# A change to a kernel

A Trainium2 kernel in raw Bass for eight cores. Each change is traced through the code before it is run; then its result is given, and at the end why.

## The inputs

From the reference program:

~~~python
kernel_name = 'mk_vit_tower_postln_d1_tok_img256_r4_b70ae5'
~~~

The reference program's inputs, by name, type and shape, before any split over the cores:

~~~text
x: float32 [128, 64, 64, 3]
L0_tok_fc0_w: float32 [3, 32]
L0_tok_fc0_b: float32 [32]
L0_tok_sw0: float32 [32, 32, 20, 20]
L0_tok_cw0: float32 [32, 32]
L0_tok_cb0: float32 [32]
L0_tok_sw1: float32 [32, 32, 20, 20]
L0_tok_cw1: float32 [32, 32]
L0_tok_cb1: float32 [32]
L0_tok_sw2: float32 [32, 32, 20, 20]
L0_tok_cw2: float32 [32, 32]
L0_tok_cb2: float32 [32]
L0_tok_sw3: float32 [32, 32, 20, 20]
L0_tok_cw3: float32 [32, 32]
L0_tok_cb3: float32 [32]
L0_tok_fc1_w: float32 [32, 64]
L0_tok_fc1_b: float32 [64]
L0_tok_fc2_w: float32 [64, 1]
L0_tok_fc2_b: float32 [1]
L0_attn_Wk: float32 [64, 64]
L0_attn_Wv: float32 [64, 64]
L0_attn_Wr: float32 [64, 64]
L0_attn_Wo: float32 [64, 64]
L0_attn_Wk_ffn: float32 [64, 256]
L0_attn_Wv_ffn: float32 [256, 64]
L0_attn_Wr_ffn: float32 [64, 64]
L0_attn_g1: float32 [64]
L0_attn_b1: float32 [64]
L0_attn_g2: float32 [64]
L0_attn_b2: float32 [64]
L0_attn_spatial_decay: float32 [64]
L0_attn_spatial_first: float32 [64]
L0_ffn_W1: float32 [64, 256]
L0_ffn_b1: float32 [256]
L0_ffn_Wg: float32 [256, 8]
L0_ffn_bg: float32 [8]
L0_ffn_Wd: float32 [8, 256, 64]
L0_ffn_bd: float32 [8, 64]
~~~

## The kernel

This version passes the check below. Parts that the changes do not touch are left out, as marked.

~~~python
from contextlib import ExitStack
import numpy as np
import concourse.bass as bass
from concourse import mybir
F32 = mybir.dt.float32
ALU = mybir.AluOpType
ACT = mybir.ActivationFunctionType
AX = mybir.AxisListType
B, HW, CH, MODES, LAYERS = 128, 64, 32, 20, 4
G = 16
CORES = B // G
PAIRS, QUADS = G // 2, G // 4
J = 4
OCTS = PAIRS // J
OCT = 2 * HW * HW
KR = 2 * MODES
HID, E = 256, 8
T64, CT = HW, HW
TOK, TILES = G * HW // 2, G * HW // 128
TAIL_W = (("ident", 128), ("wk", 128), ("wv", 128), ("wr", 128), ("wo", 128), ("wr_f", 128), ("wk_f", 2 * HID), ("w1", 2 * HID),
          ("wv_f", 2 * CT), ("wg", 2 * E), ("wd", 2 * E * CT), ("b1m", 2), ("bd", TOK), ("bg", TILES * E), ("rank", TILES * E),
          ("g1", 1), ("b1", 1), ("g2", 1), ("b2", 1), ("decay", 1), ("first", 1), ("eps", 1))
TAIL_WORDS = sum(words for name, words in TAIL_W)
NEG = -1e38
FC2_COLS = 15 + 32
FC = 128 + FC2_COLS
W_MODES = list(range(0, MODES, 2)) + list(range(1, MODES, 2))
def dft_tables():
# ... lines 29 to 36 left out
    for i in range(2):
        over_h[i, :, 0, 0], over_h[i, :, 0, 1] = cos, -sin
        over_h[i, :, 1, 0], over_h[i, :, 1, 1] = sin, cos
        rows = back_h[64 * i:64 * i + KR].reshape(4, 2, 5, 2, 2, 4, 8)
        c6, s6 = (a.T.reshape(4, 5, 4, 2, 8).transpose(0, 1, 3, 2, 4) for a in (cos, sin))
        rows[:, 0, :, :, 0], rows[:, 1, :, :, 0] = c6, -s6
        rows[:, 0, :, :, 1], rows[:, 1, :, :, 1] = s6, c6
        back_w[64 * i:64 * i + MODES, i], back_w[64 * i + 32:64 * i + 32 + MODES, i] = (twice * cos.T)[W_MODES], (-twice * sin.T)[W_MODES]
    for i in range(J):
        for odd in range(2):
            over_w[i, :, odd, 0, :, i // 2, i % 2], over_w[i, :, odd, 1, :, i // 2, i % 2] = cos[:32, odd::2], -sin[:32, odd::2]
    return {"t_over_w": over_w.reshape(128, J * KR), "t_over_h": over_h.reshape(128, 2 * KR),
# ... lines 49 to 51 left out
            "t_bias": np.concatenate([np.eye(128), np.tile(np.arange(128) % CH == 24, (128, 1))], axis=1)}
def build(nc, t, out):
    with ExitStack() as ctx:
        def sem(name):
            return ctx.enter_context(nc.semaphore(name))
        MODE_WORDS = CH // 2 * KR * G + 2 * 5 * MODES * CH
        fc0_w = ctx.enter_context(nc.sbuf_tensor("fc0_parts", [128, 256], F32))[:, :]
        WORDS = 53208 - 256 - MODE_WORDS
        arena = ctx.enter_context(nc.sbuf_tensor("arena", [128, WORDS], F32))
        with nc.sbuf_tensor("modes", [128, MODE_WORDS], F32) as modes:
            pass
        parts = ctx.enter_context(nc.sbuf_tensor("parts", [128, MODE_WORDS], F32))
        ps = ctx.enter_context(nc.psum_tensor("ps", [128, 8, 512], F32))
        top = [0]
        def take(n):
            top[0] += n
            assert top[0] <= WORDS, top
            return arena[:, top[0] - n:top[0]]
# ... lines 70 to 75 left out
        TW = 4096
        T = [take(TW), take(TW)]
        XT = take(4096)
        GEL = ([T[i // 4][:, 1024 * (i % 4):1024 * (i % 4) + 1024] for i in range(8)]
# ... lines 80 to 82 left out
        Z = arena[:, top[0] - 8192:top[0]]
        Y = modes[:, 0:CH // 2 * KR * G]
        VW = MODES * CH
        V = [T[0][:, VW * g:VW * g + VW] for g in range(5)] + [Y[:, 8192 + VW * g:8192 + VW * g + VW] for g in range(3)]
        ZS = [Y[:, 0:8192], Z]
        SW = 5 * 8 * CH
        stage = take(SW)
        SF = 5 * MODES * CH
        S = modes[:, MODE_WORDS - 2 * SF:MODE_WORDS - SF]
        W = [take(8 * 128) for a in range(5)] + [T[1][:, a * 1024:(a + 1) * 1024] for a in range(4)] + [T[0][:, 2560:3584]]
        W_ALL = arena[:, top[0] - 5 * 1024:top[0]]
# ... lines 94 to 97 left out
        XQ = MODE_WORDS - SF
# ... lines 99 to 103 left out
        SLOTS = 4
# ... lines 105 to 108 left out
        NCONST = 4
        consts, biases_loaded, quads_loaded, layer_w = (sem(n) for n in ("consts", "biases_loaded", "quads_loaded", "layer_w"))
        gated = sem("gated")
        xin_loaded = [sem(f"xin_loaded{i}") for i in range(SLOTS)]
        fc0_loaded, fc0_summed, fc0_negated, bias_sb, bias_ps, ones_loaded = (
            sem(n) for n in ("fc0_loaded", "fc0_summed", "fc0_negated", "bias_sb", "bias_ps", "ones_loaded"))
        xq_ready, fold0_ps, x0_ps, x0_dve, idle_ready = (sem(n) for n in ("xq_ready", "fold0_ps", "x0_ps", "x0_dve", "idle_ready"))
        x_ready = sem("x_ready")
        halves_sb, halves_dve, t_sb, y_ps, y_sb = (sem(n) for n in ("halves_sb", "halves_dve", "t_sb", "y_ps", "y_sb"))
        f2_ps, xt_sb = sem("f2_ps"), sem("xt_sb")
        staged, w_spread, a_spread = [sem(f"staged{i}") for i in range(3)], sem("w_spread"), sem("a_spread")
        mix_ps, s_sb = sem("mix_ps"), sem("s_sb")
        v_loaded, v_first = [sem(f"v_loaded{i}") for i in range(PAIRS)], sem("v_first")
        z_ps, z_dve, o_ps = sem("z_ps"), sem("z_dve"), sem("o_ps")
        fc_loaded = sem("fc_loaded")
        fc1_ps, g_sb, fc2_ps, ht_sb = (sem(n) for n in ("fc1_ps", "g_sb", "fc2_ps", "ht_sb"))
        tp_ps, c_ps = sem("tp_ps"), sem("c_ps")
        tail_loaded, stored, dve_step, var_in, std_in = (sem(n) for n in ("tail_loaded", "stored", "dve_step", "var_in", "std_in"))
        ln_in, hT_sb, kvr_ps, y_in, wo_ps = sem("ln_in"), sem("hT_sb"), sem("kvr_ps"), sem("y_in"), sem("wo_ps")
        kf_ps, r2_ps, relu_sb, kk_sb, vf_ps = sem("kf_ps"), sem("r2_ps"), sem("relu_sb"), sem("kk_sb"), sem("vf_ps")
        w1_ps, hid_sb, hid_lo_sb, wd_split, lg_ps = (sem(n) for n in ("w1_ps", "hid_sb", "hid_lo_sb", "wd_split", "lg_ps"))
        prod_sb, ex_ps, gates_in, gT_ps, gT_sb = sem("prod_sb"), sem("ex_ps"), sem("gates_in"), sem("gT_ps"), sem("gT_sb")
        bd_ps, bd_sb, v_in, sig_sb, scan_in = sem("bd_ps"), sem("bd_sb"), sem("v_in"), sem("sig_sb"), sem("scan_in")
        top_in, past_in, p_in, exp_sb, logits_in = sem("top_in"), sem("past_in"), sem("p_in"), sem("exp_sb"), sem("logits_in")
        centred, summed, prod_act, new_v_in = sem("centred"), sem("summed"), sem("prod_act"), sem("new_v_in")
        pool_y, x1_in, hx_in, out_ready = sem("pool_y"), sem("x1_in"), sem("hx_in"), sem("out_ready")
        block = ctx.enter_context(nc.Block())
        def bank(i):
            return ps[:, i, :]
        Y_RING, F2_PAIRS, S_RING, Z_PAIRS = (4, 5, 6, 7), (0, 2), (4, 5, 6, 7), (4, 6)
        OUT_PAIRS, LAST_PAIRS = (0, 2) * 6 + (4, 6, 0, 2), (0, 2) * 8
        UNITS = ((0, 0, 0), (0, 1, 0), (0, 2, 0), (0, 0, 1), (0, 3, 0), (0, 1, 1), (1, 0, 0), (0, 2, 1),
                 (1, 1, 0), (0, 3, 1), (1, 2, 0), (1, 0, 1), (1, 3, 0), (1, 1, 1), (1, 2, 1), (1, 3, 1))
        HID_RING, EX_RING, TP_BANKS = (0, 1, 2, 4), (3, 5, 6), ((0, 7), (6, 0), (6, 0))
        WARM_FIRST, WARM_SECOND = 3, 4
        WARM = (4, 0, 11, 3, 1, 4, 1, 1)
        FC_ORDER = tuple(range(0, 12, 2)) + tuple(range(1, 12, 2)) + tuple(range(12, 32))
        FC1_PAIRS, FC2_BANK = (4, 6) * 3 + (0, 2) + (4, 6, 2) * 8, 0
        def fc_block(n):
            return G * (n % 2) + n // 2
        def r(ap):
            return ap.bitcast(mybir.dt.float32r)
        def out_pair(l, n):
            return (LAST_PAIRS if l == LAYERS - 1 else OUT_PAIRS)[n]
        def bank8(i):
            return ps[:, i, :].rearrange("p (h w) -> p h w", h=8)
        def load_x(eng):
            for s in range(SLOTS):
                src = t["x"][s // 2, :, 2048 * (s % 2):2048 * (s % 2) + 2048].rearrange("p (q f) -> q p f", q=4)
                eng.dma_start(xq[:, 512 * s:512 * s + 512], src).then_inc(xin_loaded[s], 16)
        def x0_half(s, i, half):
            h0 = 32 * (s % 2) + 16 * half
            return x[:, s // 2 * OCT:(s // 2 + 1) * OCT].rearrange("p (h i w) -> p i h w", h=HW, i=2)[:, i, h0:h0 + 16, :]
        def x0_psum(g, half):
            b = X0_BANKS[g] + 2 * half
            return ps[:, b:b + 2, :].rearrange("p b (h w) -> p (b h) w", w=HW)
        def xcols(c, i):
            o, k = divmod(c, 8)
            return x[:, o * OCT:(o + 1) * OCT].rearrange("p (h i w) -> p i h w", h=HW, i=2)[:, i, 8 * k:8 * k + 8, :]
        ACT_SPREADS = {7: 4, 12: 6}
        POOL_SPREADS = {n: i + 1 for i, n in enumerate(n for n in range(15) if n not in ACT_SPREADS)}
        def x_rows(l, u, hh):
            last = max(n for n, (o, k, i) in enumerate(UNITS) if (o, i) == divmod(u, 2) and k // 2 == hh)
            return (l - 1) * 32 + 24 + 2 * (last + 1)
        FOLDS = [(u, hh) for u in range(2) for hh in range(2)] + [(u, hh) for hh in range(2) for u in (2, 3)]
        TURNS = (0, 1, 2, 3, 4, 6, 5, 7)
        DVE_FOLDS = (12, 13)
        def half_sums(eng, ops, l, q, done):
            e, odd = l * 16 + q, q % 2
            u, hh = FOLDS[q // 2]
            if q >= 6:
                eng.wait_ge(t_sb, l * 16 + 2 * TURNS.index((q - 6) // 2) + q % 2 + 1)
            else:
                eng.wait_ge(t_sb, l * 16)
            eng.wait_ge(x_ready, x_rows(l, u, hh))
            src = x[:, u // 2 * OCT:(u // 2 + 1) * OCT].rearrange(
                "p (h i v w) -> p i v h w", h=HW, i=2, v=2)[:, u % 2, :, 32 * hh:32 * hh + 32, :]
            ops.tensor_tensor(halves[e % 6].rearrange("p (h w) -> p h w", w=32), src[:, 0], src[:, 1],
                              ALU.subtract if odd else ALU.add).then_inc(done, 1)
        def spread(n, by_act=False):
            tt, a = divmod(n, 5)
            Q = 4 if tt < 2 else 2
# ... lines 191 to 200 left out
        def s_part(s, tt, a):
            return s[:, a * 640:a * 640 + 640].rearrange("p (o y) -> p o y", o=CH)[:, :, 8 * tt:min(8 * tt + 8, MODES)]
        def z_pair(n):
            return Z_PAIRS[n % 2]
        def z_turn(n):
            g, oh = divmod(n, 2)
            j0 = 4 * (g // 2 % 2) + g % 2
            dst = ZS[g // 4].rearrange("p (h j o e) -> p j o h e", h=16, j=8, e=2)
            return dst[:, j0:j0 + 3:2, 16 * oh:16 * oh + 16], ps[:, z_pair(n):z_pair(n) + 2, :]
        def load_v(eng, g, c0=0, c1=VW, loaded=None, sides=(0, 1)):
            for kk in sides:
                p0 = 4 * (g // 2) + 2 * kk + g % 2
                src = S[p0:p0 + 113:16, :].rearrange("p (a f) -> p a f", a=5)[:, :, c0:c1]
                eng.dma_start(V[g][64 * kk:64 * kk + KR, c0:c1], src).then_inc(loaded or v_loaded[g], 16)
        tail_w = W_ALL[:, 0:TAIL_WORDS]
        c0, cut = 0, {}
        for name, words in TAIL_W:
            cut[name] = tail_w[:, c0:c0 + words]
            c0 += words
        bufs = [x[:, TOK * i:TOK * i + TOK] for i in range(2 * G)]
        (dev, hT, decay_t, v_sb, r_sb, top_now, carry_e, new_e, past_e, now_e,
         past_p, now_v, den, x1, hx, r2_sb, vf_sb, moe, res) = bufs[:19]
        new_v = moe
        kk, hid = x[:, 19 * TOK:23 * TOK], x[:, 23 * TOK:27 * TOK]
        o_all, q_all, p_all = (x[:, 27 * TOK + (TOK + 8) * i:27 * TOK + (TOK + 8) * i + TOK + 1] for i in range(3))
        hid_hi, hid_lo, wd_hi, wd_lo = (parts[:, i:i + n] for i, n in ((0, 2048), (2048, 2048), (MODE_WORDS - SF, 1024), (MODE_WORDS - SF + 1024, 1024)))
        PROD, POOL_SUMS = (E + 1) * CT, TILES - 2
        ACT_PRODUCTS = (3, 6)
        prod = [Z[:, PROD * k:PROD * k + PROD] for k in range(TILES)]
        prod_all = Z[:, 0:PROD * TILES]
        stats = [Z[:, PROD * TILES + 64 * i:PROD * TILES + 64 * i + 64] for i in range(9)]
        bn, mv, rstd = stats[0][:, 0:6 * TILES], stats[1][:, 0:2 * TILES], stats[2][:, 0:TILES]
        lg, gate, pmax, psum_e = stats[3], stats[4], stats[5][:, 0:TILES], stats[6][:, 0:TILES]
        spare, exps = stats[7], stats[8]
        gT = Z[:, PROD * TILES + 640:PROD * TILES + 768]
        def starts(ap):
            return ap.rearrange("p (q t) -> p q t", t=T64)[:, :, 0:1]
        def by_row(ap):
            return ap.rearrange("p (m h) -> p h m", h=4)
        def by_tile(ap):
            return ap.rearrange("p (h m) -> p h m", h=4)
        def part(ap, h):
            return ap[:, 128 * h:128 * h + 128]
        def products(n):
            acts = len([m for m in ACT_PRODUCTS if m <= n])
            return (prod_act, acts) if n in ACT_PRODUCTS else (prod_sb, n + 1 - acts)
        def gated_tile(n):
            return 2 * (n % 4) + n // 4
        def tail_tensor(pe):
            mm = nc.tensor.matmul
            def keep_warm(n):
                for _ in range(n):
                    mm(bank(3), cut["ident"], cut["wd"][:, 0:TOK], start=True, stop=True)
            def turn(i, src):
                for h in range(4):
                    pe.wait_ge(ln_in, 2 * i + h // 2 + 1)
                    ins = nc.tensor.transpose(part(bank(TP_BANKS[i][h // 2]), h % 2), part(src, h), cut["ident"])
                    if h % 2:
                        ins.then_inc(tp_ps, 1)
            def hidden(w, filled):
                for i in range(2):
                    for m in range(2):
                        c = HID * i + 128 * m
                        mm(bank(HID_RING[2 * i + m]), cut[w][:, c:c + 128], hT, start=True, stop=True).then_inc(filled, 1)
            pe.wait_ge(tail_loaded, 16)
            keep_warm(WARM[0])
            turn(0, dev)
            keep_warm(WARM[1])
            pe.wait_ge(hT_sb, 2)
            for b, w in ((1, "wk"), (2, "wv"), (4, "wr")):
                mm(bank(b), cut[w], hT, start=True, stop=True).then_inc(kvr_ps, 1)
            keep_warm(WARM[2])
            pe.wait_ge(y_in, 1)
            for h in range(4):
                mm(part(bank(5), h), by_row(past_p)[:, h], cut["wo"], start=True, stop=True).then_inc(wo_ps, 1)
            keep_warm(WARM[3])
            turn(1, dev)
            keep_warm(WARM[4])
            pe.wait_ge(hT_sb, 4)
            hidden("wk_f", kf_ps)
            for h in range(4):
                mm(part(bank(7), h), part(hT, h), cut["wr_f"], start=True, stop=True).then_inc(r2_ps, 1)
            for i in range(2):
                pe.wait_ge(kk_sb, 2 * i + 2)
                for h in range(4):
                    for m in range(2):
                        c = 64 * (2 * h + i)
                        f = TOK * (2 * i + m)
                        ins = mm(bank(5)[:, c:c + 64], part(kk[:, f:f + TOK], h), cut["wv_f"][:, 64 * m:64 * m + 64],
                                 start=m == 0, stop=m == 1)
            ins.then_inc(vf_ps, 1)
            keep_warm(WARM[5])
            turn(2, dev)
            keep_warm(WARM[6])
            pe.wait_ge(hT_sb, 6)
            hidden("w1", w1_ps)
            keep_warm(WARM[7])
            for i in range(2):
                pe.wait_ge(hid_sb, 2 * i + 2)
                for h in range(4):
                    for m in range(2):
                        k, f = 2 * h + i, TOK * (2 * i + m)
                        ins = mm(bank(7)[:, E * k:E * k + E], part(hid[:, f:f + TOK], h), cut["wg"][:, E * m:E * m + E],
                                 start=m == 0, stop=m == 1)
            ins.then_inc(lg_ps, 1)
            pe.wait_ge(wd_split, 4)
            for n in range(TILES):
                i, h = divmod(n, 4)
                pe.wait_ge(hid_lo_sb, 2 * i + 2)
                if n >= 3:
                    pe.wait_ge(*products(n - 3))
                o = bank(EX_RING[n % 3])
                for m in range(2):
                    f, w = TOK * (2 * i + m), slice(TOK * m, TOK * m + TOK)
                    hi, lo = (r(part(a[:, f:f + TOK], h)) for a in (hid_hi, hid_lo))
                    mm(o, hi, r(wd_hi[:, w]), start=m == 0, stop=False)
                    mm(o, hi, r(wd_lo[:, w]), start=False, stop=False)
                    ins = mm(o, lo, r(wd_hi[:, w]), start=False, stop=m == 1)
                ins.then_inc(ex_ps, 1)
                if n == 1:
                    pe.wait_ge(gates_in, 1)
                    nc.tensor.transpose(bank(0)[0:64, 0:128], gate, cut["ident"]).then_inc(gT_ps, 1)
                    mm(bank(1), cut["ident"], dev, start=True, stop=False)
                    pe.wait_ge(gT_sb, 1)
                    mm(bank(1), gT[0:64, :], cut["bd"][0:64, :], start=False, stop=True).then_inc(bd_ps, 1)
        def tail_scalar(act):
            tables = [0]
            def table(f):
                nc.scalar.activation(spare[:, tables[0]:tables[0] + 1], cut["eps"], f)
                tables[0] += 1
            def norm(i):
                act.wait_ge(var_in, i + 1)
                nc.scalar.activation(rstd, mv.rearrange("p (k s) -> p k s", s=2)[:, :, 1], ACT.Sqrt,
                                     bias=cut["eps"]).then_inc(std_in, 1)
            def turned(i, dst, gain=1.0, bias=0.0):
                for k in range(2):
                    act.wait_ge(tp_ps, 2 * i + k + 1)
                    src = bank(TP_BANKS[i][k])[:, 0:256].rearrange("p (h m) -> p h m", h=2)
                    nc.scalar.activation(dst[:, 2 * k:2 * k + 2], src, ACT.Identity, scale=gain, bias=bias).then_inc(hT_sb, 1)
            act.wait_ge(tail_loaded, 16)
            table(ACT.Sqrt)
            norm(0)
            table(ACT.Exp)
            turned(0, by_row(hT), cut["g1"], cut["b1"])
            act.wait_ge(kvr_ps, 2)
            nc.scalar.activation(v_sb, bank(2), ACT.Identity).then_inc(v_in, 1)
            for i, ap in enumerate((carry_e, new_e, now_e)):
                act.wait_ge(scan_in, i + 1)
                nc.scalar.activation(ap, ap, ACT.Exp).then_inc(exp_sb, 1)
            act.wait_ge(past_in, 1)
            nc.scalar.activation(past_e, past_e, ACT.Exp).then_inc(exp_sb, 1)
# ... lines 352 to 355 left out
            table(ACT.Sigmoid)
            turned(1, by_tile(hT), cut["g2"], cut["b2"])
            for f in range(4):
                act.wait_ge(kf_ps, f + 1)
                nc.scalar.activation(kk[:, TOK * f:TOK * f + TOK], bank(HID_RING[f]), ACT.Relu).then_inc(relu_sb, 1)
            act.wait_ge(r2_ps, 4)
            nc.scalar.activation(r2_sb, bank(7), ACT.Sigmoid).then_inc(sig_sb, 1)
# ... lines 363 to 366 left out
            for f in range(4):
                act.wait_ge(w1_ps, f + 1)
                nc.scalar.activation(hid[:, TOK * f:TOK * f + TOK], bank(HID_RING[f]), ACT.Gelu,
                                     bias=cut["b1m"][:, f % 2:f % 2 + 1]).then_inc(hid_sb, 1)
            table(ACT.Exp)
            act.wait_ge(logits_in, 1)
            nc.scalar.activation(exps, lg, ACT.Exp).then_inc(exp_sb, 1)
            table(ACT.Sqrt)
            act.wait_ge(bd_ps, 1)
            nc.scalar.activation(prod_all.rearrange("p (k e c) -> p k e c", k=TILES, c=CT)[:, :, 0],
                                 bank(1).rearrange("p (k c) -> p k c", c=CT), ACT.Identity).then_inc(bd_sb, 1)
            for n in ACT_PRODUCTS:
                k = gated_tile(n)
                act.wait_ge(ex_ps, n + 1)
                act.wait_ge(gates_in, 1)
                for e in range(E):
                    ins = nc.scalar.mul(prod[k][:, CT * (e + 1):CT * (e + 2)], bank(EX_RING[n % 3])[:, CT * e:CT * e + CT],
                                        gate[:, E * k + e:E * k + e + 1])
                ins.then_inc(prod_act, 1)
            norm(3)
        def tail_gpsimd(pool):
            pool.wait_ge(tail_loaded, 16)
            pool.wait_ge(o_ps, LAYERS * 32)
            for m in range(2):
                w = slice(TOK * m, TOK * m + TOK)
                nc.gpsimd.tensor_tensor(r(wd_hi[:, w]), cut["wd"][:, w], zero.to_broadcast([128, TOK]),
                                        ALU.add).then_inc(wd_split, 1)
                pool.wait_ge(wd_split, 2 * m + 1)
                nc.gpsimd.tensor_tensor(r(wd_lo[:, w]), cut["wd"][:, w], wd_hi[:, w], ALU.subtract).then_inc(wd_split, 1)
            pool.wait_ge(v_in, 1)
            pool.wait_ge(exp_sb, 2)
# ... lines 398 to 405 left out
            pool.wait_ge(pool_y, 2)
            nc.gpsimd.tensor_tensor(past_p, past_p, now_v, ALU.add).then_inc(pool_y, 1)
            pool.wait_ge(pool_y, 3)
            pool.wait_ge(sig_sb, 1)
            nc.gpsimd.tensor_tensor(past_p, past_p, r_sb, ALU.mult).then_inc(pool_y, 1)
            pool.wait_ge(x1_in, 1)
            nc.gpsimd.tensor_tensor(hx, ht, x1, ALU.add).then_inc(hx_in, 1)
            for n in range(POOL_SUMS):
                k = gated_tile(n)
                pool.wait_ge(*products(n))
                lower, upper = (prod[k][:, c:c + E // 2 * CT] for c in (CT, CT + E // 2 * CT))
                nc.gpsimd.tensor_tensor(lower, lower, upper, ALU.add).then_inc(summed, 1)
        def tail_vector(dve):
            steps, norms = [0], [0]
            def step(ins):
                steps[0] += 1
                ins.then_inc(dve_step, 1)
                dve.wait_ge(dve_step, steps[0])
            tt, stt = nc.vector.tensor_tensor, nc.vector.scalar_tensor_tensor
            reduce = nc.vector.tensor_reduce
            def tile(ap, k):
                return ap[:, CT * k:CT * k + CT]
            def moments(src, k):
                return nc.vector.bn_stats(bn[:, 6 * k:6 * k + 6], tile(src, k))
            def aggregate(k):
                return nc.vector.bn_aggr(mv[:, 2 * k:2 * k + 2], bn[:, 6 * k:6 * k + 6])
            def tiles(ap):
                return ap.rearrange("p (k c) -> p k c", c=CT)
            def normalise(src, dst, done):
                norms[0] += 1
                dve.wait_ge(var_in, norms[0])
                means = mv.rearrange("p (k s) -> p k s", s=2)[:, :, 0:1]
                tt(tiles(dst), tiles(src), means.to_broadcast([128, TILES, CT]), ALU.subtract).then_inc(centred, 1)
                dve.wait_ge(std_in, norms[0])
                step(nc.vector.reciprocal(rstd, rstd))
                dve.wait_ge(centred, norms[0])
                for i in range(2):
                    half, k = dst[:, TOK // 2 * i:TOK // 2 * (i + 1)], slice(TILES // 2 * i, TILES // 2 * (i + 1))
                    scale = rstd[:, k].rearrange("p (k o) -> p k o", o=1).to_broadcast([128, TILES // 2, CT])
                    tt(tiles(half), tiles(half), scale, ALU.mult).then_inc(done, 1)
            def layer_norm(src, dst, done):
                for k in range(TILES):
                    ins = moments(src, k)
                step(ins)
                for k in range(TILES):
                    ins = aggregate(k)
                ins.then_inc(var_in, 1)
                normalise(src, dst, done)
            layer_norm(ht, dev, ln_in)
            dve.wait_ge(tail_loaded, 16)
            nc.vector.memset(o_all[:, 0:1], NEG)
            nc.vector.memset(q_all[:, 0:1], 0.0)
            nc.vector.memset(p_all[:, 0:1], 0.0)
            nc.vector.tensor_scalar(cut["first"], cut["first"], 1.0 / T64, None, ALU.mult)
            step(nc.vector.tensor_scalar(cut["decay"], cut["decay"], 1.0 / T64, None, ALU.mult))
            step(nc.vector.tensor_copy(decay_t, cut["decay"].to_broadcast([128, TOK])))
            step(nc.vector.memset(starts(decay_t), NEG))
            k_ps = bank(1)
            o_prev, o_now = o_all[:, 0:TOK], o_all[:, 1:TOK + 1]
            dve.wait_ge(kvr_ps, 1)
            step(nc.vector.tensor_tensor_scan(o_now, decay_t, k_ps, NEG, ALU.add, ALU.max))
            step(stt(carry_e, o_prev, cut["decay"], o_now, ALU.add, ALU.subtract))
            nc.vector.memset(starts(carry_e), NEG).then_inc(scan_in, 1)
            tt(new_e, k_ps, o_now, ALU.subtract).then_inc(scan_in, 1)
            dve.wait_ge(scan_in, 2)
            step(nc.vector.memset(starts(o_prev), NEG))
            stt(top_now, k_ps, cut["first"], o_prev, ALU.add, ALU.max).then_inc(top_in, 1)
            dve.wait_ge(top_in, 1)
            stt(now_e, k_ps, cut["first"], top_now, ALU.add, ALU.subtract).then_inc(scan_in, 1)
            dve.wait_ge(exp_sb, 2)
            step(nc.vector.tensor_tensor_scan(q_all[:, 1:TOK + 1], carry_e, new_e, 0.0, ALU.mult, ALU.add))
            nc.vector.memset(starts(q_all[:, 0:TOK]), 0.0)
            dve.wait_ge(new_v_in, 1)
            step(nc.vector.tensor_tensor_scan(p_all[:, 1:TOK + 1], carry_e, new_v, 0.0, ALU.mult, ALU.add))
            nc.vector.memset(starts(p_all[:, 0:TOK]), 0.0).then_inc(p_in, 1)
            dve.wait_ge(exp_sb, 4)
            step(tt(den, past_e, q_all[:, 0:TOK], ALU.mult))
            step(tt(den, den, now_e, ALU.add))
            step(nc.vector.reciprocal(den, den))
            dve.wait_ge(pool_y, 4)
            tt(past_p, past_p, den, ALU.mult).then_inc(y_in, 1)
            dve.wait_ge(wo_ps, 4)
            tt(x1, ht, bank(5), ALU.add).then_inc(x1_in, 1)
            dve.wait_ge(x1_in, 1)
            layer_norm(x1, dev, ln_in)
            for f in range(4):
                dve.wait_ge(relu_sb, f + 1)
                k = kk[:, TOK * f:TOK * f + TOK]
                tt(k, k, k, ALU.mult).then_inc(kk_sb, 1)
            dve.wait_ge(vf_ps, 1)
            dve.wait_ge(sig_sb, 2)
            step(tt(vf_sb, r2_sb, bank(5), ALU.mult))
            dve.wait_ge(hx_in, 1)
            step(tt(x1, hx, vf_sb, ALU.add))
            layer_norm(x1, dev, ln_in)
            for f in range(4):
                c = slice(TOK * f, TOK * f + TOK)
                dve.wait_ge(hid_sb, f + 1)
                step(nc.vector.tensor_copy(r(hid_hi[:, c]), hid[:, c]))
                tt(r(hid_lo[:, c]), hid[:, c], hid_hi[:, c], ALU.subtract).then_inc(hid_lo_sb, 1)
            def te(ap):
                return ap.rearrange("p (k e) -> p k e", e=E)
            def over_e(ap):
                return ap.rearrange("p (k o) -> p k o", o=1).to_broadcast([128, TILES, E])
            dve.wait_ge(lg_ps, 1)
            step(tt(lg, bank(7)[:, 0:E * TILES], cut["bg"], ALU.add))
            step(reduce(pmax, te(lg), AX.X, ALU.max))
            tt(te(lg), te(lg), over_e(pmax), ALU.subtract).then_inc(logits_in, 1)
            dve.wait_ge(logits_in, 1)
            step(stt(gate, lg, 0.0, cut["rank"], ALU.is_equal, ALU.mult))
            step(reduce(pmax, te(gate), AX.X, ALU.max))
            step(tt(te(gate), te(gate), over_e(pmax), ALU.is_equal))
            dve.wait_ge(exp_sb, 5)
            step(reduce(psum_e, te(exps), AX.X, ALU.add))
            step(nc.vector.reciprocal(psum_e, psum_e))
            tt(te(gate), te(gate), over_e(psum_e), ALU.mult).then_inc(gates_in, 1)
            dve.wait_ge(gates_in, 1)
            def product(n):
                k = gated_tile(n)
                dve.wait_ge(ex_ps, n + 1)
                tt(prod[k][:, CT:PROD].rearrange("p (e c) -> p e c", e=E), bank(EX_RING[n % 3]).rearrange("p (e c) -> p e c", e=E),
                   gate[:, E * k:E * k + E].rearrange("p (e o) -> p e o", o=1).to_broadcast([128, E, CT]),
                   ALU.mult).then_inc(prod_sb, 1)
            def expert_sum(n):
                k = gated_tile(n)
                dve.wait_ge(bd_sb, 1)
                if n < POOL_SUMS:
                    dve.wait_ge(summed, n + 1)
                else:
                    dve.wait_ge(*products(n))
                m = 1 + (E // 2 if n < POOL_SUMS else E)
                step(reduce(tile(moe, k), prod[k][:, 0:CT * m].rearrange("p (e c) -> p c e", e=m), AX.X, ALU.add))
                step(moments(moe, k))
                return aggregate(k)
            product(0)
            dve.wait_ge(gT_ps, 1)
            nc.vector.tensor_copy(gT[0:64, :], bank(0)[0:64, 0:128]).then_inc(gT_sb, 1)
            product(1)
            for n in range(2, TILES):
                if n not in ACT_PRODUCTS:
                    product(n)
                expert_sum(n - 2)
            expert_sum(TILES - 2)
            expert_sum(TILES - 1).then_inc(var_in, 1)
            normalise(moe, res, out_ready)
        @block.gpsimd
        def _(pool):
            pool.dma_start(quads, t["t_quads"]).then_inc(quads_loaded, 16)
            nc.gpsimd.memset(zero, 0.0).then_inc(gated, 1)
            pool.wait_ge(gated, 1)
            def fold(l, quarters):
                for q in quarters:
                    half_sums(pool, nc.gpsimd, l, q, halves_sb)
            pool.wait_ge(quads_loaded, 16)
            pool.wait_ge(staged[0], 16)
            for n in range(5):
                spread(n)
            for l in range(LAYERS):
                pool.wait_ge(staged[1], l * 16 + 16)
                pool.wait_ge(y_ps, l * 32 + 32)
                for n in (5, 6, 8, 9):
                    spread(n)
                pool.wait_ge(staged[2], l * 16 + 16)
                for n in (10, 11, 13, 14):
                    pool.wait_ge(mix_ps, l * 15 + n - 9)
                    spread(n)
                if l + 1 < LAYERS:
                    pool.wait_ge(staged[0], l * 16 + 32)
                    for n in range(5):
                        spread(n)
                    pool.wait_ge(v_first, 32 * (l + 1))
                    for g in range(PAIRS):
                        pool.wait_ge(v_loaded[g], 32 * (l + 1))
                    fold(l + 1, [q for q in range(16) if q not in DVE_FOLDS])
            tail_gpsimd(pool)
        @block.sync
        def _(sp):
            load_x(sp)
            for dst, name in ((over_w, "t_over_w"), (over_h, "t_over_h"),
                              (back_h, "t_back_h"), (back_w, "t_back_w")):
                sp.dma_start(dst, t[name]).then_inc(consts, 16)
            sp.dma_start(stage, t["sw"][0, 0:128]).then_inc(staged[0], 16)
            sp.wait_ge(w_spread, 5)
            sp.dma_start(stage, t["sw"][0, 128:256]).then_inc(staged[1], 16)
            for l in range(LAYERS):
                if l:
                    sp.wait_ge(x_ready, l * 32 + 24)
                sp.dma_start(cwb, t["cwb"][l]).then_inc(layer_w, 16)
                sp.wait_ge(w_spread, l * 13 + 9)
                sp.wait_ge(a_spread, l * 6 + 4)
                sp.dma_start(stage[0:64, :], t["sw"][l, 256:320]).then_inc(staged[2], 16)
                sp.wait_ge(s_sb, l * 15 + 15)
                load_v(sp, 0, 0, VW // 2, v_first, sides=(0,))
                load_v(sp, 0, VW // 2, VW, sides=(0,))
                load_v(sp, 1, sides=(0,))
                for g in range(2, PAIRS):
                    load_v(sp, g)
                sp.wait_ge(w_spread, l * 13 + 13)
                if l + 1 < LAYERS:
                    sp.wait_ge(a_spread, l * 6 + 6)
                    sp.dma_start(stage, t["sw"][l + 1, 0:128]).then_inc(staged[0], 16)
                    sp.wait_ge(w_spread, l * 13 + 18)
                    sp.dma_start(stage, t["sw"][l + 1, 128:256]).then_inc(staged[1], 16)
            sp.wait_ge(mix_ps, LAYERS * 15)
            sp.dma_start(tail_w, t["tail_w"]).then_inc(tail_loaded, 16)
            sp.wait_ge(v_first, 32 * LAYERS)
            for g in range(PAIRS):
                sp.wait_ge(v_loaded[g], 32 * LAYERS)
            sp.dma_start(fc_raw, t["fc_w"]).then_inc(fc_loaded, 16)
            for i in range(2):
                sp.dma_start(fc2_w[1][64 * i:64 * i + 64, :], t["fc_w"][64 - 64 * i:128 - 64 * i, 128:FC]).then_inc(fc_loaded, 16)
            for i in range(2):
                c = slice(TOK // 2 * i, TOK // 2 * (i + 1))
                sp.wait_ge(out_ready, i + 1)
                sp.dma_start(out[:, c], res[:, c]).then_inc(stored, 16)
            sp.wait_ge(stored, 32)
        @block.tensor
        def _(pe):
            mm = nc.tensor.matmul
            pe.wait_ge(idle_ready, 1)
            for n in range(WARM_FIRST):
                mm(bank(1), idle[:, 0:128], idle, start=True, stop=True)
            pe.wait_ge(bias_sb, 1)
            for i in range(2):
                m = mm(bank(2)[:, 128 * i:128 * i + 128], bias_t[:, 128:256], bias_rows, start=True, stop=True)
            m.then_inc(bias_ps, 1)
            for n in range(WARM_SECOND):
                mm(bank(1), idle[:, 0:128], idle, start=True, stop=True)
            pe.wait_ge(fc0_negated, 1)
            def fold0(g):
                s, i = FOLD0[g]
                pe.wait_ge(xq_ready, s + 1)
                for odd in range(2):
                    for v in range(2):
                        for q in range(4):
                            rows = slice(32 * q, 32 * q + 32)
                            o = bank(FOLD0_BANKS[g] + q)[:, 256 * odd:256 * odd + 256].rearrange("p (h w) -> p h w", w=32)
                            w = (fc0_n if odd and v else fc0_w)[rows, 128 * i:128 * i + 128]
                            src = xq[rows, 512 * s:512 * s + 512].rearrange("p (h v w) -> p v h w", v=2, w=32)[:, v]
                            m = mm(o, w, src, start=v == 0, stop=v == 1)
                m.then_inc(fold0_ps, 1)
            def x0(g):
                s, i = X0_ORDER[g]
                for q in range(4):
                    rows = slice(32 * q, 32 * q + 32)
                    m = mm(bank(X0_BANKS[g] + q), fc0_w[rows, 128 * i:128 * i + 128], xq[rows, 512 * s:512 * s + 512],
                           start=True, stop=True)
                m.then_inc(x0_ps, 1)
            def fc1(k):
# ... lines 655 to 660 left out
                for j in range(4):
                    for e in (2 * k, 2 * k + 1):
                        rows, a, c0 = slice(32 * j, 32 * j + 32), (j + e) % 2, 512 * fc_block(FC_ORDER[e])
                        ins = mm(bank(FC1_PAIRS[e] + j // 2)[64 * a:64 * a + 64, :], fc1_w[rows, 64 * (j % 2):64 * (j % 2) + 64],
                                 x[rows, c0:c0 + 512], start=True, stop=True)
                ins.then_inc(fc1_ps, 1)
            def fc2(b):
                pe.wait_ge(g_sb, max(FC_ORDER.index(2 * b), FC_ORDER.index(2 * b + 1)) + 1)
                for half in range(2):
                    for v in (2 * b, 2 * b + 1):
                        e, q = FC_ORDER.index(v), 2 * half + v % 2
                        ins = mm(bank(FC2_BANK)[32 * q:32 * q + 32, :], fc2_w[e % 2][:, 15 - b:47 - b],
                                 gel[e][:, 512 * half:512 * half + 512], start=b == 0, stop=b == G - 1)
                ins.then_inc(fc2_ps, 1)
            fold0(0)
            fold0(1)
# ... lines 677 to 679 left out
            for l in range(LAYERS):
                pe.wait_ge(consts, 16 * NCONST)
                for u in range(4):
# ... lines 683 to 690 left out
                    for k in range(8):
# ... lines 692 to 696 left out
                        for c in range(2):
                            o = bank(Y_RING[n % 4])[:, 160 * c:160 * c + 160].rearrange("p (x v m) -> p x v m", x=2, v=2)
                            for odd in range(2):
                                for p in range(0, 128, 64):
                                    c0 = odd * 2048 + (2 * k + c) * 128
                                    m = mm(o[p:p + 64, :, odd], T[u % 2][:, c0 + p // 64:c0 + 128:2], over_w[:, 80 * odd:80 * odd + 80],
                                           start=True, stop=True)
                        m.then_inc(y_ps, 1)
                for n in range(6):
# ... lines 706 to 716 left out
                    for out_ri in range(2):
                        for ri in range(2):
                            for q in range(4 if tt < 2 else 2):
                                for e in range(2):
                                    rows, t0, c0 = slice(64 * e, 64 * e + 64), MODES * (2 * ri + out_ri), (MODES * ri + 8 * tt + 2 * q + k2) * 256
                                    m = mm(bank(F2_PAIRS[n % 2] + e)[32 * q:32 * q + MODES, 256 * out_ri:256 * out_ri + 256],
                                           over_h[rows, t0:t0 + MODES], Y[rows, c0:c0 + 256], start=ri == 0, stop=ri == 1)
                    m.then_inc(f2_ps, 1)
                for n in range(15):
                    tt, a = divmod(n, 5)
                    P = 128 if tt < 2 else 64
# ... lines 728 to 757 left out
                def channels(m):
# ... lines 759 to 762 left out
                    for g in range(2):
                        for n in (2 * m, 2 * m + 1):
                            o, k, i = UNITS[n]
                            for a in range(2):
                                rows, cols = (slice(64 * b, 64 * b + 64) for b in (a, a ^ i))
                                ins = mm(bank8(out_pair(l, n) + g)[cols], cw[rows, rows],
                                         xcols(8 * o + 2 * k + g, i)[rows], start=True, stop=False)
                    ins.then_inc(c_ps, 1)
                def finish(n):
                    o, k, i = UNITS[n]
                    pe.wait_ge(z_dve, l * 16 + 8 * o + 4 * i + 4)
                    pe.wait_ge(c_ps, l * 8 + n // 2 + 1)
                    for h in range(8):
                        for a in range(2):
                            z0 = (4 * k + h // 2) * 512 + (4 * i + 2 * a) * 64 + h % 2
                            for g in range(2):
                                q, cols = slice(64 * g, 64 * g + 64), slice(64 * a, 64 * a + 64)
                                m = mm(bank(out_pair(l, n) + g)[cols, 64 * h:64 * h + 64],
                                       ZS[o][q, z0:z0 + 127:2], back_w[q, q], start=False, stop=h == 7)
                    m.then_inc(o_ps, 2)
# ... lines 783 to 829 left out
            def x0(g, half):
                act.wait_ge(x0_ps, g + 1)
                nc.scalar.activation(x0_half(*X0_ORDER[g], half), x0_psum(g, half), ACT.Identity).then_inc(x_ready, 2)
# ... lines 833 to 860 left out
                def fc_gelu(e):
                    act.wait_ge(fc1_ps, e // 2 + 1)
                    if e >= 18:
                        act.wait_ge(fc2_ps, FC_ORDER[e - 10] // 2 + 1)
                    pair = ps[:, FC1_PAIRS[e]:FC1_PAIRS[e] + 2, :].rearrange("p b f -> p (b f)")
                    nc.scalar.activation(gel[e], pair, ACT.Gelu, bias=fc1_b).then_inc(g_sb, 1)
# ... lines 867 to 881 left out
        def _(dve):
# ... lines 883 to 886 left out
            dve.wait_ge(bias_ps, 1)
            nc.vector.tensor_tensor(fc0_w, fc0_raw, bank(2)[:, 0:256], ALU.add).then_inc(fc0_summed, 1)
            dve.wait_ge(fc0_summed, 1)
            nc.vector.tensor_scalar(fc0_n, fc0_w, -1.0, None, ALU.mult).then_inc(fc0_negated, 1)
            def turn0(g):
                s, i = FOLD0[g]
                dve.wait_ge(fold0_ps, g + 1)
                for odd in range(2):
                    src = ps[:, FOLD0_BANKS[g]:FOLD0_BANKS[g] + 4, 256 * odd:256 * odd + 256]
                    dst = T[i][:, 2048 * odd:2048 * odd + 2048].rearrange(
                        "p (c h e) -> p h c e", h=HW, e=2)[:, 32 * (s % 2):32 * (s % 2) + 32]
                    nc.vector.transpose(dst, src).then_inc(t_sb, 1)
            def turn(l, u, quarter):
                hh, odd = divmod(quarter, 2)
                q = 2 * FOLDS.index((u, hh)) + odd
                e = l * 16 + q
                if q in DVE_FOLDS:
                    dve.wait_ge(halves_dve, (l - 1) * 2 + q - 11)
                else:
                    dve.wait_ge(halves_sb, (l - 1) * 14 + (q if q < 12 else q - 2) + 1)
                src = halves[e % 6].rearrange("p (h w) -> p h w", w=32)
                dst = T[u % 2][:, 2048 * odd:2048 * odd + 2048].rearrange(
                    "p (c h e) -> p h c e", h=HW, e=2)[:, 32 * hh:32 * hh + 32]
                nc.vector.transpose(dst, src).then_inc(t_sb, 1)
# ... lines 911 to 914 left out
            for l in range(LAYERS):
# ... lines 916 to 925 left out
                for n in range(6):
                    M = 128 if n < 4 else 64
# ... lines 928 to 953 left out
            dve.wait_ge(fc2_ps, G)
            nc.vector.tensor_scalar(ht, bank(FC2_BANK), fc2_b, None, ALU.add).then_inc(ht_sb, 1)
            dve.wait_ge(ht_sb, 1)
            tail_vector(dve)
def twice(a):
    n = a.shape[1]
    d = np.zeros((128, 2 * n), a.dtype)
    d[:64, :n], d[64:, n:] = a, a
    return d
def tail_weights(a):
    A, F = "L0_attn_", "L0_ffn_"
    halves = lambda w: w.reshape(2, 128, -1).transpose(1, 0, 2).reshape(128, -1)
    column = lambda v: np.tile(v, 2).reshape(128, 1)
# ... lines 967 to 969 left out
    w = {"ident": np.eye(128, dtype=np.float32), "wk": twice(a[A + "Wk"]), "wv": twice(a[A + "Wv"]), "wr": twice(a[A + "Wr"]),
# ... lines 971 to 973 left out
         "bg": np.tile(a[F + "bg"], (128, TILES)),
         "rank": np.tile(np.arange(E, 0, -1).astype(np.float32), (128, TILES)),
# ... lines 976 to 979 left out
def laid_out(inputs):
# ... lines 981 to 985 left out
    F = a["x"].dtype
    d["fc0_w"] = np.zeros((128, 256), F)
    for q, i, j in np.ndindex(4, 2, J):
        row, col = 32 * q + 12 * i + 3 * j, 128 * i + CH * j
# ... lines 990 to 1002 left out
    d["fc_b"] = np.stack([np.tile(a["L0_tok_fc0_b"], 4), np.tile(a["L0_tok_fc1_b"], 2),
# ... lines 1004 to 1009 left out
def kernel(**inputs):
    import concourse.bacc as bacc
    from concourse.bass_utils import run_bass_kernel_spmd
    nc = bacc.Bacc("TRN2", target_bir_lowering=False, num_devices=1)
    in_maps = laid_out(inputs)
    t = {k: nc.dram_tensor(k, v.shape, F32, kind="ExternalInput").ap() for k, v in in_maps[0].items()}
    out = nc.dram_tensor("out", (128, TOK), F32, kind="ExternalOutput").ap()
    build(nc, t, out)
    r = run_bass_kernel_spmd(nc, in_maps, core_ids=list(range(CORES)))
    h = np.stack([r.results[c]["out"] for c in range(CORES)])
    return h.reshape(CORES, 2, OCTS, 2, 16, 4, 2, CT).transpose(0, 2, 1, 3, 6, 4, 5, 7).reshape(B, HW, CT)
~~~

## The check

Each version is built for the chip and then run in the instruction-level simulator with its race detector on. The run must end, and the outputs must be finite and agree with the reference within bounds. A version can fail by a data race, a semaphore race, a deadlock, NaN or inf, wrong values, a read of memory that it has not written, or a refusal by the build. The simulator fills memory that was never written with NaN and refuses most reads of bytes that still belong to an earlier tile. The race detector takes semaphore waits and drains, with what follows from them, as order. Queue order serves between TensorE's matmuls and transposes, except in the row-tile case below; on another engine it does not order a compute instruction's write after an earlier compute instruction's read, whatever the distance. It also counts as data races, when nothing orders them, two engines on one PSUM bank and 32-partition quadrant, reads included; two matmuls from different row tiles of one tiling mode into one bank and quadrant; and two Pool instructions in which different Q7 cores both read or both write the same 16 partitions, the cores being counted from each operand's start partition. A wait on an engine's compute instruction covers its earlier compute instructions. Most reads of SBUF or PSUM bytes last written under another tensor's name are refused, padding included.

## Change 1, to the kernel above

~~~diff
--- before.py
+++ after.py
@@ -131,6 +131,7 @@
         bd_ps, bd_sb, v_in, sig_sb, scan_in = sem("bd_ps"), sem("bd_sb"), sem("v_in"), sem("sig_sb"), sem("scan_in")
         top_in, past_in, p_in, exp_sb, logits_in = sem("top_in"), sem("past_in"), sem("p_in"), sem("exp_sb"), sem("logits_in")
         centred, summed, prod_act, new_v_in = sem("centred"), sem("summed"), sem("prod_act"), sem("new_v_in")
+        lgT_ps, lgT_sb, moe_in, bn_in = sem("lgT_ps"), sem("lgT_sb"), sem("moe_in"), sem("bn_in")
         pool_y, x1_in, hx_in, out_ready = sem("pool_y"), sem("x1_in"), sem("hx_in"), sem("out_ready")
         block = ctx.enter_context(nc.Block())
         def bank(i):
@@ -139,9 +140,10 @@
         OUT_PAIRS, LAST_PAIRS = (0, 2) * 6 + (4, 6, 0, 2), (0, 2) * 8
         UNITS = ((0, 0, 0), (0, 1, 0), (0, 2, 0), (0, 0, 1), (0, 3, 0), (0, 1, 1), (1, 0, 0), (0, 2, 1),
                  (1, 1, 0), (0, 3, 1), (1, 2, 0), (1, 0, 1), (1, 3, 0), (1, 1, 1), (1, 2, 1), (1, 3, 1))
-        HID_RING, EX_RING, TP_BANKS = (0, 1, 2, 4), (3, 5, 6), ((0, 7), (6, 0), (6, 0))
+        HID_RING, EX_RING, TP_BANKS = (0, 1, 2, 4), (3, 0, 2), ((0, 7), (6, 0), (6, 0))
         WARM_FIRST, WARM_SECOND = 3, 4
-        WARM = (4, 0, 11, 3, 1, 4, 1, 1)
+        WARM = (4, 0, 11, 3, 1, 4, 1)
+        LG_BANKS = (7, 2)
         FC_ORDER = tuple(range(0, 12, 2)) + tuple(range(1, 12, 2)) + tuple(range(12, 32))
         FC1_PAIRS, FC2_BANK = (4, 6) * 3 + (0, 2) + (4, 6, 2) * 8, 0
         def fc_block(n):
@@ -232,7 +234,7 @@
         bn, mv, rstd = stats[0][:, 0:6 * TILES], stats[1][:, 0:2 * TILES], stats[2][:, 0:TILES]
         lg, gate, pmax, psum_e = stats[3], stats[4], stats[5][:, 0:TILES], stats[6][:, 0:TILES]
         spare, exps = stats[7], stats[8]
-        gT = Z[:, PROD * TILES + 640:PROD * TILES + 768]
+        gT, lgT = (Z[:, PROD * TILES + a:PROD * TILES + b] for a, b in ((640, 768), (768, 1024)))
         def starts(ap):
             return ap.rearrange("p (q t) -> p q t", t=T64)[:, :, 0:1]
         def by_row(ap):
@@ -294,14 +296,24 @@
             keep_warm(WARM[6])
             pe.wait_ge(hT_sb, 6)
             hidden("w1", w1_ps)
-            keep_warm(WARM[7])
+            def logits(i):
+                for m in range(2):
+                    f = TOK * (2 * i + m)
+                    for h in range(4):
+                        ins = mm(bank(LG_BANKS[i])[32 * h:32 * h + E, 0:128], cut["wg"][:, E * m:E * m + E],
+                                 part(hid[:, f:f + TOK], h), start=m == 0, stop=m == 1)
+                ins.then_inc(lgT_ps, 1)
+            pe.wait_ge(hid_sb, 2)
+            logits(0)
+            mm(bank(1), cut["ident"], dev, start=True, stop=False)
+            pe.wait_ge(hid_sb, 4)
+            logits(1)
+            pe.wait_ge(lgT_sb, 2)
             for i in range(2):
-                pe.wait_ge(hid_sb, 2 * i + 2)
                 for h in range(4):
-                    for m in range(2):
-                        k, f = 2 * h + i, TOK * (2 * i + m)
-                        ins = mm(bank(7)[:, E * k:E * k + E], part(hid[:, f:f + TOK], h), cut["wg"][:, E * m:E * m + E],
-                                 start=m == 0, stop=m == 1)
+                    rows = slice(32 * h, 32 * h + E)
+                    ins = mm(bank(4 + h)[:, E * i:E * i + E], lgT[rows, 128 * i:128 * i + 128], cut["ident"][rows, rows],
+                             start=True, stop=True)
             ins.then_inc(lg_ps, 1)
             pe.wait_ge(wd_split, 4)
             for n in range(TILES):
@@ -319,8 +331,8 @@
                 ins.then_inc(ex_ps, 1)
                 if n == 1:
                     pe.wait_ge(gates_in, 1)
-                    nc.tensor.transpose(bank(0)[0:64, 0:128], gate, cut["ident"]).then_inc(gT_ps, 1)
-                    mm(bank(1), cut["ident"], dev, start=True, stop=False)
+                    nc.tensor.transpose(bank(4)[0:64, 0:128], gate, cut["ident"]).then_inc(gT_ps, 1)
+                if n == 2:
                     pe.wait_ge(gT_sb, 1)
                     mm(bank(1), gT[0:64, :], cut["bd"][0:64, :], start=False, stop=True).then_inc(bd_ps, 1)
         def tail_scalar(act):
@@ -498,17 +510,25 @@
             dve.wait_ge(hx_in, 1)
             step(tt(x1, hx, vf_sb, ALU.add))
             layer_norm(x1, dev, ln_in)
+            def logits_out(i):
+                c = slice(128 * i, 128 * i + 128)
+                dve.wait_ge(lgT_ps, i + 1)
+                nc.vector.tensor_copy(lgT[:, c], bank(LG_BANKS[i])[:, 0:128]).then_inc(lgT_sb, 1)
             for f in range(4):
                 c = slice(TOK * f, TOK * f + TOK)
                 dve.wait_ge(hid_sb, f + 1)
                 step(nc.vector.tensor_copy(r(hid_hi[:, c]), hid[:, c]))
                 tt(r(hid_lo[:, c]), hid[:, c], hid_hi[:, c], ALU.subtract).then_inc(hid_lo_sb, 1)
+                if f in (1, 2):
+                    logits_out(f - 1)
+            def by_head(ap):
+                return ap.rearrange("p (h f) -> p h f", h=4)
             def te(ap):
                 return ap.rearrange("p (k e) -> p k e", e=E)
             def over_e(ap):
                 return ap.rearrange("p (k o) -> p k o", o=1).to_broadcast([128, TILES, E])
             dve.wait_ge(lg_ps, 1)
-            step(tt(lg, bank(7)[:, 0:E * TILES], cut["bg"], ALU.add))
+            step(tt(by_head(lg), ps[:, 4:8, 0:2 * E], by_head(cut["bg"]), ALU.add))
             step(reduce(pmax, te(lg), AX.X, ALU.max))
             tt(te(lg), te(lg), over_e(pmax), ALU.subtract).then_inc(logits_in, 1)
             dve.wait_ge(logits_in, 1)
@@ -534,19 +554,32 @@
                 else:
                     dve.wait_ge(*products(n))
                 m = 1 + (E // 2 if n < POOL_SUMS else E)
-                step(reduce(tile(moe, k), prod[k][:, 0:CT * m].rearrange("p (e c) -> p c e", e=m), AX.X, ALU.add))
-                step(moments(moe, k))
-                return aggregate(k)
+                reduce(tile(moe, k), prod[k][:, 0:CT * m].rearrange("p (e c) -> p c e", e=m), AX.X, ALU.add).then_inc(moe_in, 1)
+            def expert_moments(n):
+                dve.wait_ge(moe_in, n + 1)
+                moments(moe, gated_tile(n)).then_inc(bn_in, 1)
+            def expert_aggregate(n):
+                dve.wait_ge(bn_in, n + 1)
+                return aggregate(gated_tile(n))
             product(0)
             dve.wait_ge(gT_ps, 1)
-            nc.vector.tensor_copy(gT[0:64, :], bank(0)[0:64, 0:128]).then_inc(gT_sb, 1)
+            nc.vector.tensor_copy(gT[0:64, :], bank(4)[0:64, 0:128]).then_inc(gT_sb, 1)
             product(1)
             for n in range(2, TILES):
                 if n not in ACT_PRODUCTS:
                     product(n)
                 expert_sum(n - 2)
-            expert_sum(TILES - 2)
-            expert_sum(TILES - 1).then_inc(var_in, 1)
+                if n > 2:
+                    expert_moments(n - 3)
+                if n > 3:
+                    expert_aggregate(n - 4)
+            for n in range(TILES, TILES + 2):
+                expert_sum(n - 2)
+                expert_moments(n - 3)
+                expert_aggregate(n - 4)
+            expert_moments(TILES - 1)
+            expert_aggregate(TILES - 2)
+            expert_aggregate(TILES - 1).then_inc(var_in, 1)
             normalise(moe, res, out_ready)
         @block.gpsimd
         def _(pool):
~~~

### Trace

1. The hunks in order:
 - Four semaphores are added: lgT_ps, lgT_sb, moe_in, bn_in.
 - EX_RING goes from (3,5,6) to (3,0,2). WARM loses its eighth entry. LG_BANKS = (7,2) is new.
 - lgT is new: words PROD*TILES+768 to +1024 of Z.
 - tail_tensor: logits are now built expert-by-token in banks 7 and 2, copied by the Vector engine, and turned back into banks 4 to 7. The `ident`×`dev` matmul into bank 1 moves earlier.
 - gT transposes into bank 4, and the bd matmul moves to n == 2.
 - tail_vector: logits_out follows f = 1 and f = 2, and the bias add reads `ps[:, 4:8, 0:2 * E]`.
 - expert_sum splits into sum, moments and aggregate, run as a pipeline on moe_in and bn_in.

2. Constants: TILES = 16*64/128 = 8 and PROD = 9*64 = 576, so PROD*TILES = 4608. Stats end at 5184, gT is 5248 to 5376, and lgT is 5376 to 5632, inside the 8192 words of Z. WARM is indexed 0 to 6 and has 7 entries. The printed semaphore list plus four stays below the 256 on the core, of which some are reserved.

3. Does lgT overlap something live whose definition is left out? ZS[1] is all of Z, and the last layer's `z_turn` transposes rewrite it, so nothing loaded earlier for the tail can live there. The fc weights are loaded after v_loaded, without a wait for z work, and are dead by the logits in any case. Should ht lie there, its last readers are x1 and hx, and `dve.wait_ge(hx_in, 1)` precedes logits_out. Any gel tile there was consumed by fc2 before `dve.wait_ge(fc2_ps, G)`. The bytes stay under the name arena and are fully written by the copy before the tensor engine reads them.

4. logits(0): waits hid_sb 2, so kk-style blocks f = 0 and 1 of hid exist. For m = 0,1 and h = 0..3 the stationary is wg [128,8], the moving is hid [128,128], and the output is bank 7 rows 32h to 32h+8. K = 128 and each h is a column tile in its own quadrant. start at m = 0 clears only that quadrant, so m = 1 accumulates correctly despite the interleaving. The earlier reader of bank 7 is the r2 Sigmoid: DVE waits sig_sb 2 before x1, then ln_in, hT_sb 6. Closed.

5. logits(1): waits hid_sb 4; bank 2 held w1 f = 2, read by the third Gelu. That read is finished at hid_sb 3. The matmul into bank 1 between them needs the f = 1 Gelu finished, which hid_sb 2 gives, and dev complete, which the ln_in 6 waits of turn(2) give. dev is not written again, since the last normalise writes res.

6. Does logits_out read unwritten PSUM? It copies all 128 partitions, columns 0 to 128, though only 8 rows per quadrant are new. In bank 7 the other rows hold r2, whose h = 0 matmul wrote 128 partitions of those columns. In bank 2 they hold w1 f = 2, also 128 partitions. Both are written and finite, and only rows 32h to 32h+8 are used later.

7. Could the copies collide with another engine? Copy 0 reads bank 7 while the tensor engine writes banks 1 and 2 and ScalarE reads 2 or 4. Copy 1 reads bank 2 after lgT_ps 2, which follows hid_sb 4, so ScalarE has left bank 2. The tensor engine's next instructions stand behind `pe.wait_ge(lgT_sb, 2)`. Deadlock test: copy 1 stands before DVE's f = 3, but lgT_ps 2 depends on ScalarE only, and Gelu waits w1_ps only. No cycle.

8. Turning back: stationary lgT [8,128] at partition 32h, moving ident[32h.., 32h..] [8,8] on the same partitions, output bank 4+h columns 8i to 8i+8. Do different row tiles share a bank? h = 0,1,2,3 use banks 4,5,6,7; i = 1 revisits each with the same row tile. start=True at i = 1 clears bits and keeps the i = 0 data. Former readers: bank 4 the f = 3 Gelu (hid_sb 4), bank 5 the vf product (before ln_in 5), bank 6 turn(2) (hT_sb 6), bank 7 copy 0 (lgT_sb). lg_ps rides on the last matmul; the Trainium skill's TensorE page says matmuls complete in program order even when tiled.

9. Bias add: by_head(lg) is [128,4,16]; element 16h+8i+e equals E*k+e with k = 2h+i, the old layout, and bg matches. One input is PSUM, one SBUF. Meanwhile the tensor engine writes only 3, 0, 2, disjoint from 4 to 7. At n == 1 it waits gates_in, issued by DVE after this read, before transposing into bank 4. The [64,128] output fits.

10. EX_RING: n = 0 uses bank 3, formerly keep_warm only. n = 1 uses bank 0, whose Gelu f = 0 has completed. n = 2 uses bank 2, freed by lgT_sb 2. n = 3 waits products(0) = (prod_sb,1); n = 4 waits (prod_sb,2); n = 5 waits (prod_sb,3); n = 6 waits (prod_act,1) for bank 3; n = 7 waits (prod_sb,4) for bank 0. Each matches the last reader of its bank.

11. Does bank 1's open group survive? After `ident`×`dev` no matmul names bank 1 until bd at n == 2, so the bits stay set and bd adds. Liveness: gT_sb needs product(0), then gT_ps, which the tensor engine gives after n = 1. ex_ps 3 is issued before the gT_sb wait. bd_ps, bd_sb, then expert_sum(0) after product(2). No wait points back.

12. DVE pipeline: trip n = 2 runs sum 0; n = 3 sum 1, moments 0; n = 4 sum 2, moments 1, aggregate 0; n = 7 sum 5, moments 4, aggregate 3. The tail loop runs n = 8 (6,5,4) and n = 9 (7,6,5), then moments 7, aggregates 6 and 7. All eight of each run once.

13. Does dropping step lose an order? moments(n) waits moe_in n+1, incremented in index order by the reduces; aggregate(n) waits bn_in n+1. Writes are to disjoint tiles. Earlier reads of bn were closed by var_in 3, and of mv by std_in 3 and centred 3. The final var_in rides on aggregate 7 and covers 6; ScalarE and normalise both wait for var_in 4. moe is complete through moe_in 8. For n = 6 and 7 the product waits remain, (prod_act,2) and (prod_sb,6).

14. Parts of tail_scalar and tail_gpsimd are left out; no argument above needs an unseen line beyond ScalarE's norm and table steps, which the change does not touch.

15. No fault found. The riskiest access is the row-tiled turn-back into banks 4 to 7, closed by `bank(4 + h)` giving every row tile its own bank and by `pe.wait_ge(lgT_sb, 2)`. The expectation is that the version passes.

Verdict before the run: it passes the check (chance of passing: 88 in 100).

### Result

The version passed the check. It also gave the right result on a Trainium2 chip.

## Why change 1 passed

A near version failed with a data race:

~~~text
PsumBankConflict: PSUM bank conflict (core 0): PE WRITE(ps) and the earlier PE WRITE(ps) both use PSUM bank 0, partitions 0-31, and nothing orders them: the earlier instruction is PE instruction #5026 and engine PE is only synchronized with PE instructions through #5016. PSUM collision: two Tensor Engine matmuls from different row tiles (stationary operands at SBUF partitions 0 and 32, tiling mode 32x128) write the same PSUM bank quadrant (partitions 0-127 and 0-127) without ordering. The PE array runs different row tiles of one tiling mode concurrently; on trn2 this is NRT error 1004 (PSUM_COLLISION) at 4 or more fp32 columns per matmul and silently wrong sums at 1-2 columns.
[cut]
~~~

From that version to this one (the hunks that bear on the fault; 3 others are left out):

~~~diff
--- before.py
+++ after.py
@@ -141,5 +141,5 @@
         UNITS = ((0, 0, 0), (0, 1, 0), (0, 2, 0), (0, 0, 1), (0, 3, 0), (0, 1, 1), (1, 0, 0), (0, 2, 1),
                  (1, 1, 0), (0, 3, 1), (1, 2, 0), (1, 0, 1), (1, 3, 0), (1, 1, 1), (1, 2, 1), (1, 3, 1))
-        HID_RING, EX_RING, TP_BANKS = (0, 1, 2, 4), (3, 5, 6), ((0, 7), (6, 0), (6, 0))
+        HID_RING, EX_RING, TP_BANKS = (0, 1, 2, 4), (3, 0, 2), ((0, 7), (6, 0), (6, 0))
         WARM_FIRST, WARM_SECOND = 3, 4
         WARM = (4, 0, 11, 3, 1, 4, 1)
@@ -309,9 +309,9 @@
             pe.wait_ge(hid_sb, 4)
             logits(1)
+            pe.wait_ge(lgT_sb, 2)
             for i in range(2):
-                pe.wait_ge(lgT_sb, i + 1)
                 for h in range(4):
-                    k, rows = 2 * h + i, slice(32 * h, 32 * h + E)
-                    ins = mm(bank(0)[:, E * k:E * k + E], lgT[rows, 128 * i:128 * i + 128], cut["ident"][rows, rows],
+                    rows = slice(32 * h, 32 * h + E)
+                    ins = mm(bank(4 + h)[:, E * i:E * i + E], lgT[rows, 128 * i:128 * i + 128], cut["ident"][rows, rows],
                              start=True, stop=True)
             ins.then_inc(lg_ps, 1)
@@ -527,5 +529,5 @@
                 return ap.rearrange("p (k o) -> p k o", o=1).to_broadcast([128, TILES, E])
             dve.wait_ge(lg_ps, 1)
-            step(tt(lg, bank(0)[:, 0:E * TILES], cut["bg"], ALU.add))
+            step(tt(by_head(lg), ps[:, 4:8, 0:2 * E], by_head(cut["bg"]), ALU.add))
             step(reduce(pmax, te(lg), AX.X, ALU.max))
             tt(te(lg), te(lg), over_e(pmax), ALU.subtract).then_inc(logits_in, 1)
~~~

The place most easily broken is the turn-back of the logits. `lgT[rows, 128 * i:128 * i + 128]` starts at SBUF partition 32h with 8 rows, so h = 0 to 3 are four row tiles, each writing all 128 output partitions. Queue order on TensorE does not separate the writes of different row tiles of one tiling mode into one PSUM bank and quadrant. The rule comes from the check, the message and the PSUM page alike.

The near version wrote `bank(0)[:, E * k:E * k + E]` for every h. The message names row tiles at partitions 0 and 32 in bank 0; the pair is likely h = 0 and h = 1. Disjoint columns did not help. Here `bank(4 + h)` gives each row tile its own bank, and i = 1 returns to a bank only with the same row tile.

More lines had to follow. The bias add reads `ps[:, 4:8, 0:2 * E]`. EX_RING became (3, 0, 2), because expert tile n = 1 is issued before `pe.wait_ge(gates_in, 1)`, and under (3, 5, 6) it could write bank 5 during that read (that mixture: not run). `pe.wait_ge(lgT_sb, 2)` orders the copies out of banks 7 and 2 before bank 7 is rewritten, though `lgT_sb` 1 would already cover the copy out of bank 7. The chip run also gave the right result.

The trace in hindsight. The forecast was right. Step 8 decided it: it asked whether different row tiles share a bank and closed on `bank(4 + h)`; the near version's message confirms that this was the real risk. Three statements are false. Step 9, "writes only 3, 0, 2": before gates_in, which DVE gives after the add, only n = 0 and n = 1 are issued, so banks 3 and 0. Step 10, "bank 3, formerly keep_warm only": FC1_PAIRS and OUT_PAIRS contain pair 2, which covers banks 2 and 3. Step 14 says that nothing unseen is needed beyond ScalarE's norm and table steps. Steps 4 and 8 rest on `hT_sb` 6 and `sig_sb` 2, and the printed lines show neither ScalarE's turned copy for turn 2, which gives `hT_sb` 5 and 6, nor the first of the two `sig_sb` increments. None of the three alters the finding. Step 3 argued around the unprinted places of ht, gel and the fc weights, and step 14 set aside left-out tail lines; the pass settles both for this check.

To carry over. When small-K matmuls take operands from different 32-partition groups, check that no two row tiles of one tiling mode write one PSUM bank and quadrant without a wait or a drain between them, even at disjoint columns. When the outputs spread to more banks, recheck every other user of those banks.
